# A change to a kernel

A Trainium2 kernel in raw Bass. Each change is traced through the code before it is run; then its result is given, and at the end why.

## The inputs

The reference program's inputs, by name, type and shape:

~~~text
x: float32 [4, 512, 256]
ctx_1024: float32 [4, 512, 256]
mask_Bx1xS2_ik0: int32 [4, 1, 512]
mask_BxSxS2_ik0: int32 [4, 512, 512]
L0_attn_Wq: float32 [256, 256]
L0_attn_bq: float32 [256]
L0_attn_Wk: float32 [256, 256]
L0_attn_bk: float32 [256]
L0_attn_Wv: float32 [256, 256]
L0_attn_bv: float32 [256]
L0_xattn_Wq: float32 [256, 256]
L0_xattn_bq: float32 [256]
L0_xattn_Wk: float32 [256, 256]
L0_xattn_bk: float32 [256]
L0_xattn_Wv: float32 [256, 256]
L0_xattn_bv: float32 [256]
L0_ffn_Wr: float32 [256, 8]
L0_ffn_br: float32 [8]
L0_ffn_W1: float32 [8, 256, 512]
L0_ffn_b1: float32 [8, 512]
L0_ffn_W2: float32 [8, 512, 256]
L0_ffn_b2: float32 [8, 256]
L1_attn_Wq: float32 [256, 256]
L1_attn_Wk: float32 [256, 256]
L1_attn_Wv: float32 [256, 256]
L1_attn_Wo: float32 [256, 256]
L1_xattn_Wq: float32 [256, 256]
L1_xattn_bq: float32 [256]
L1_xattn_Wk: float32 [256, 256]
L1_xattn_bk: float32 [256]
L1_xattn_Wv: float32 [256, 256]
L1_xattn_bv: float32 [256]
L1_xattn_Wo: float32 [256, 256]
L1_xattn_bo: float32 [256]
L1_ffn_Wqkv: float32 [6, 256, 3072]
L1_ffn_q_scale: float32 [6, 64]
L1_ffn_k_scale: float32 [6, 64]
L1_ffn_Wo: float32 [6, 1024, 256]
L1_ffn_ln_g: float32 [6, 256]
L1_ffn_ln_b: float32 [6, 256]
L1_ffn_W1: float32 [6, 256, 1364]
L1_ffn_b1: float32 [6, 1364]
L1_ffn_W2: float32 [6, 682, 256]
L1_ffn_b2: float32 [6, 256]
~~~

## The kernel

This version passes the check below. Parts that the changes do not touch are left out, as marked.

~~~python
from contextlib import ExitStack, contextmanager
import concourse.bass as bass
from concourse import mybir
P = 128
F32 = mybir.dt.float32
ALU = mybir.AluOpType
ACT = mybir.ActivationFunctionType
AX = mybir.AxisListType
PSUM_BANKS = 8
BANK = 512
LOWEST = -3.0e38
LN_EPS = 1e-5
MASKED = -1.0e30
class Psum:
    def __init__(self, shared, first=0):
        self.first = first
# ... lines 17 to 20 left out
        assert key not in self.bank, key
# ... lines 22 to 25 left out
    def ap(self, key):
        return self.tensor[:, self.bank[key], :]
    def sem_filled(self, key):
        return self.filled[self.bank[key]]
    def sem_drained(self, key):
        return self.drained[self.bank[key]]
# ... lines 32 to 39 left out
    def count(self, key, it):
        return self.start(key, it) + self.number[key]
class MlpStageWeights:
    def __init__(self, nc, ctx, shared, w, tabs):
        L, D, QKV = w["Wqkv"].shape
        INNER, HID, TB, DH = QKV // 3, w["W2"].shape[1], 4, 64
        KC, OC, HC = D // P, INNER // P, -(-HID // P)
        HREM = HID - (HC - 1) * P
        def sb(name, shape):
            return ctx.enter_context(nc.sbuf_tensor("f_" + name, shape, F32, side="right"))
        def sem(name):
            return shared["sems"].enter_context(nc.semaphore("f_" + name))
        self.source, self.tabs, self.HC, self.HREM, self.HID = w, tabs, HC, HREM, HID
# ... lines 53 to 56 left out
        self.b1a = sb("b1a", [P, HC])
        self.b1g = sb("b1g", [P, HC])
# ... lines 59 to 65 stand in the diff
        self.consts = sem("consts")
    def load_first(self, sp):
        sp.dma_start(self.rope[:], self.tabs["rope"]).then_inc(self.consts, 16)
        sp.dma_start(self.band[:], self.tabs["band"]).then_inc(self.consts, 16)
        self.load_attn(sp, 0)
        self.load_wo(sp, 0)
    def place_mlp(self, nc, ctx):
        _, KC, _ = self.wqkv.shape
        D = self.wo.shape[2]
        self.w1 = ctx.enter_context(nc.sbuf_tensor("f_w1", [P, KC, 2 * self.HID], F32))
        self.w2 = ctx.enter_context(nc.sbuf_tensor("f_w2", [P, self.HC, D], F32))
# ... lines 77 to 94 left out
def stage_l1_ffn(nc, shared, weights, before):
    ident, x_all = shared["ident"], shared["x"]
    w = weights.source
    L, D, QKV = w["Wqkv"].shape
    INNER = QKV // 3
    HID = w["W2"].shape[1]
    H, DH = 16, 64
    WINDOW = 64
    TB = 4
    NB = x_all.shape[1] // TB
# ... lines 105 to 108 left out
    HALF = INNER // 2
    G = H // 4
    QK_SCALE = 8.0
    with ExitStack() as ctx:
        def sb(name, shape):
            return ctx.enter_context(nc.sbuf_tensor("f_" + name, shape, F32))
        def sem(name):
            return shared["sems"].enter_context(nc.semaphore("f_" + name))
        tab = sb("tab", [P, TB, 4, DH])
# ... lines 118 to 120 left out
        qks, rope, band = weights.qks, weights.rope, weights.band
        w_attn, w_wo, w_ffn, consts = weights.w_attn, weights.w_wo, weights.w_ffn, weights.consts
# ... lines 123 to 127 left out
        ss = sb("ss", [P, 2, 4 * 8])
        rn = sb("rn", [P, 2, 4 * 8])
# ... lines 130 to 143 stand in the diff
        xnT = sb("xnT", [P, KC, TB * P])
        stat = sb("stat", [P, TB, 12])
        mv = sb("mv", [P, TB, 2])
        rstd = sb("rstd", [P, 2, TB])
# ... lines 148 to 153 stand in the diff
        xin_ready = sem("xin_ready")
        sq_ready = sem("sq_ready")
# ... lines 156 to 189 left out
        def iteration():
            yield from [("xs",), *project(0, range(6)), ("ln",), ("pow", 0), *project(1, (0, 1)), ("xn",)]
            yield from [("norm", 0), *project(1, range(2, 6)), ("pow", 1), ("tr", 0), ("xnt",)]
            for n in range(N + 3):
# ... lines 194 to 208 left out
                if 3 <= n:
                    yield ("pv", *divmod(n - 3, G))
            yield ("f2", 3)
            yield ("wo", TB - 1)
        ITS = L * NB
        phases = []
        every = list(iteration())
        for steps, first, end in (([("tab",), ("xt",)], -1, 0),
                                  ([step for step in every if step[0] not in MLP], 0, 1), (every, 1, ITS),
                                  ([step for step in every if step[0] in MLP], ITS, ITS + 1)):
            ps = Psum(shared, first)
            ring = {"p": 0, "t": 0}
# ... lines 221 to 227 stand in the diff
                    for i in range(2):
# ... lines 229 to 231 left out
                elif kind in ("qkv", "wo", "f2", "f1"):
# ... lines 233 to 236 left out
            phases.append((steps, ps, first, end))
        @contextmanager
        def each(engine, first, end):
            if end - first == 1:
                yield first
            else:
                with engine.Fori(first, end) as it:
# ... lines 244 to 256 stand in the diff
                if "attn" in which:
                    sp.wait_ge(w_attn, (l + 1) * 80)
                    sp.sem_inc(attn_weights, NB)
                if "wo" in which:
                    sp.wait_ge(w_wo, (l + 1) * 16)
                    sp.sem_inc(wo_weights, NB)
# ... lines 263 to 271 stand in the diff
                key = [step for step in every if step[0] == "qkv"][-1]
                sp.wait_ge(ps.sem_filled(key), ps.count(key, last))
                weights.load_attn(sp, l)
                key = ("wo", TB - 1)
# ... lines 276 to 285 stand in the diff
            def transposes(key, it, parts):
                pe.wait_ge(ps.sem_drained(key), ps.before(key, it))
                for n, (slot, src) in enumerate(parts):
                    mm = nc.tensor.transpose(ps.ap(key)[:, slot * P:(slot + 1) * P], src, ident[:])
                mm.then_inc(ps.sem_filled(key), 1)
            def wait_drained(key, it):
                pe.wait_ge(ps.sem_drained(key), ps.count(key, it))
            pe.wait_ge(pads, 1)
            for steps, ps, first, end in phases:
                with each(pe, first, end) as it:
                    for step in steps:
# ... lines 297 to 323 left out
                        elif kind == "s":
                            t, g = step[1:]
                            if g % 2 == 0:
                                wait_drained(("tr", t, g // 2), it)
                                wait_drained(("tr", t, 2 + g // 2), it)
# ... lines 329 to 366 stand in the diff
                            t = step[1]
# ... lines 368 to 380 left out
                        elif kind == "f1":
# ... lines 382 to 387 left out
                            for i in (1, 0):
                                key = step + (i,)
                                pe.wait_ge(ps.sem_drained(key), ps.before(key, it))
                                for c in range(KC):
                                    at = i * HID + ch * P
                                    mm = nc.tensor.matmul(ps.ap(key)[0:m, :], w1[:, c, at:at + m], xnT[:, c, :],
                                                          start=c == 0, stop=c == KC - 1)
                                mm.then_inc(ps.sem_filled(key), 1)
                        elif kind == "f2":
                            t = step[1]
                            pe.wait_ge(ps.sem_drained(step), ps.before(step, it))
                            for c in range(HC):
                                if t == 0:
                                    pe.wait_ge(h_ready, mlp_of(it) * HC + c + 1)
                                m = P if c < HC - 1 else HREM
# ... lines 403 to 417 stand in the diff
                act.wait_ge(ps.sem_filled(key), ps.count(key, it))
            act.wait_ge(pads, 1)
            for steps, ps, first, end in phases:
                with each(act, first, end) as it:
                    for step in steps:
                        kind = step[0]
                        if kind == "xt":
                            for c in range(KC):
                                key = ("xt", c)
                                wait_filled(key, it)
                                nc.scalar.copy(xsT[:, c, c:c + TB * P], ps.ap(key)).then_inc(ps.sem_drained(key), 1)
                        elif kind == "qkv":
                            t, i = step[1:]
                            if i < 4 and t >= 2:
                                old = ("tr", t - 2, i)
                                wait_filled(old, it)
# ... lines 434 to 439 left out
                            dst = raw[:, (4 * t + i) % 8, :] if i < 4 else v[:, t, (i - 4) * HALF:(i - 3) * HALF]
                            nc.scalar.copy(dst, ps.ap(step)).then_inc(ps.sem_drained(step), 1)
                        elif kind == "tr":
                            t = step[1]
                            for i in range(4):
                                key = step + (i,)
# ... lines 446 to 465 stand in the diff
                                key = ("o", t, g // 2)
# ... lines 467 to 469 left out
                                nc.scalar.copy(oT[:, 4 * (g // 2):4 * (g // 2) + 4, :],
# ... lines 471 to 490 left out
        @block.vector
        def _(dve):
            def wait_filled(key, it):
                dve.wait_ge(ps.sem_filled(key), ps.count(key, it))
            def wait_drained(key, it):
# ... lines 496 to 503 stand in the diff
            dve.wait_ge(consts, 32)
            dve.wait_ge(saved, 16)
            for steps, ps, first, end in phases:
                with each(dve, first, end) as it:
                    for step in steps:
                        kind = step[0]
                        if kind == "qkv":
# ... lines 511 to 530 left out
                            nc.vector.tensor_reduce(ss[:, t % 2, 8 * i:8 * i + 8], heads(sq[:, n % 2, :]), AX.X,
                                                    ALU.add).then_inc(ss_ready, 1)
# ... lines 533 to 537 left out
                        elif kind == "norm":
                            t = step[1]
                            dve.wait_ge(rn_ready, it * TB + t + 1)
                            nc.vector.tensor_scalar(rq8[:, t, :], rn[:, t % 2, 0:H], QK_SCALE, None, ALU.mult)
                            for i in range(2, 4):
# ... lines 543 to 545 left out
                                norm = rn[:, t % 2, 8 * i:8 * i + 8].unsqueeze(2).broadcast_to([P, 8, DH])
                                nc.vector.tensor_tensor(k, k, norm, ALU.mult).then_inc(qk_ready, 1)
                        elif kind == "s":
                            t, g = step[1:]
# ... lines 550 to 557 stand in the diff
                                dve.sem_inc(passed, 1)
# ... lines 559 to 567 stand in the diff
                                wait_drained(step + (i,), it)
# ... lines 569 to 576 stand in the diff
                            nc.vector.reciprocal(rs[:, t % 2, 4 * g:4 * g + 4],
                                                 sums[:, t % 2, 4 * g:4 * g + 4]).then_inc(rs_ready, 1)
# ... lines 579 to 585 stand in the diff
                            t = step[1]
                            if t == 0 and first > 0:
                                dve.wait_ge(x1b_ready, mlp_of(it) + 1)
                            wait_filled(step, it)
                            nc.vector.tensor_tensor(x1[:, t, :], ps.ap(step)[:, 0:D],
                                                    x_all[:, it % NB * TB + t, :],
                                                    ALU.add).then_inc(ps.sem_drained(step), 1)
                            if t == TB - 1:
                                wait_drained(step, it)
                                dve.sem_inc(x1_ready, 1)
                        elif kind == "ln":
# ... lines 597 to 603 left out
                            dve.sem_inc(passed, 1)
# ... lines 605 to 608 left out
                            nc.vector.tensor_scalar(rstd[:, 0, :], mv[:, :, 1], LN_EPS, None,
                                                    ALU.add).then_inc(eps_ready, 1)
# ... lines 611 to 618 left out
                        elif kind == "f1":
# ... lines 620 to 626 left out
                            nc.vector.scalar_tensor_tensor(
                                out=hT[0:m, ch, :], in0=ps.ap(step + (0,))[0:m], scalar=b1a[0:m, ch:ch + 1],
                                in1=hT[0:m, ch, :], op0=ALU.add, op1=ALU.mult).then_inc(h_ready, 1)
                            dve.wait_ge(h_ready, f * HC + ch + 1)
                            dve.sem_inc(ps.sem_drained(step + (0,)), 1)
                        elif kind == "f2":
# ... lines 633 to 636 left out
                            nc.vector.tensor_tensor(x_all[:, mlp_of(it) % NB * TB + t, :], ps.ap(step)[:, 0:D],
                                                    xn[:, t, :], ALU.add).then_inc(ps.sem_drained(step), 1)
                            if t == TB - 1:
                                wait_drained(step, it)
                                dve.sem_inc(x_ready, 1)
        @block.gpsimd
        def _(pool):
            pool.wait_ge(pads, 1)
            pool.wait_ge(consts, 32)
            def copy_x(it):
                nc.gpsimd.tensor_copy(xin[:], x_all[:, bass.ds(it % NB * TB, TB), :]).then_inc(xin_ready, 1)
            copy_x(0)
            pool.sem_inc(x_ready, NB - 1)
            for steps, ps, first, end in phases:
                with each(pool, first, end) as it:
                    for step in steps:
# ... lines 653 to 656 left out
                        elif kind == "tab":
                            pool.wait_ge(attn_weights, it + 2)
                            for i in range(4):
                                ins = nc.gpsimd.tensor_tensor(tab[:, :, i, :], rope[:, :, i, :],
                                                              qks[:, i:i + 1, :].broadcast_to([P, TB, DH]), ALU.mult)
                            ins.then_inc(tab_ready, 1)
                        elif kind == "qkv":
# ... lines 664 to 669 left out
                            nc.gpsimd.tensor_tensor(q, rot[:, n % 2, 0, :], rot[:, n % 2, 1, :],
                                                    ALU.add).then_inc(rope_done, 1)
# ... lines 672 to 681 left out
                        elif kind == "xnt":
                            for c in range(KC):
                                key = step + (c,)
                                pool.wait_ge(ps.sem_filled(key), ps.count(key, it))
                            pool.wait_ge(ffn_weights, mlp_of(it) + 1)
                            nc.gpsimd.tensor_tensor(xn[:], x1[:], b2[:].unsqueeze(1).broadcast_to([P, TB, D]),
                                                    ALU.add).then_inc(x1b_ready, 1)
class Norm:
    def __init__(self, nc, shared, ctx, stage, y):
        self.nc, self.y, self.x_all, self.half_pow = nc, y, shared["x"], shared["half_pow"]
        self.tiles = y.shape[1]
        def sb(name, shape):
            return ctx.enter_context(nc.sbuf_tensor(f"{stage}_{name}", shape, F32))
        def sem(name):
            return shared["sems"].enter_context(nc.semaphore(f"{stage}_{name}"))
# ... lines 697 to 705 left out
    def vector(self, dve, it):
# ... lines 707 to 711 left out
        dve.sem_inc(self.passed, 1)
# ... lines 713 to 716 left out
        nc.vector.tensor_scalar(self.rstd[:, 0, :], self.mv[:, :, 1], LN_EPS, None, ALU.add).then_inc(self.eps_ready, 1)
# ... lines 718 to 726 left out
def stage_wide_attention(nc, shared, stage, w, rope, cross):
    ident, x_all = shared["ident"], shared["x"]
    D = x_all.shape[2]
    TB = 4
    NB = x_all.shape[1] // TB
    S = TB * P
    KC = D // P
    scale = float(D) ** -0.5 if cross else 128.0 ** -0.5
    with ExitStack() as ctx:
        def sb(name, shape, dt=F32):
            return ctx.enter_context(nc.sbuf_tensor(f"{stage}_{name}", shape, dt))
        def sem(name):
            return shared["sems"].enter_context(nc.semaphore(f"{stage}_{name}"))
        ps = Psum(shared)
# ... lines 741 to 743 left out
        qT = sb("qT", [P, KC, S])
        kT = sb("kT", [P, KC, S])
        v = sb("v", [P, TB, D])
        prob = sb("prob", [P, 2, S])
        pT = sb("pT", [P, 2, S])
# ... lines 749 to 782 left out
        steps += [("pt", TB - 1), ("pv", TB - 1), ("ln",)]
        banks = {"xt": (0, 1), "q": (2, 3), "k": (0, 1), "v": (2, 3)}
        for step in steps:
# ... lines 786 to 791 left out
            elif kind == "pt":
                ps.fill(step, 0 + step[1] % 2)
# ... lines 794 to 800 stand in the diff
                return
            with sp.Fori(0, NB) as it:
# ... lines 803 to 806 left out
        @block.tensor
        def _(pe):
            def empty(key, it):
                pe.wait_ge(ps.sem_drained(key), ps.before(key, it))
            def drained(key, it):
                pe.wait_ge(ps.sem_drained(key), ps.count(key, it))
# ... lines 813 to 837 left out
                                mm = nc.tensor.matmul(ps.ap(key), w["W" + kind][:, c, e * P:(e + 1) * P],
                                                      (xT if kind == "q" else srcT)[:, c, :],
                                                      start=c == 0, stop=c == KC - 1)
# ... lines 841 to 922 left out
        def _(dve):
# ... lines 924 to 941 left out
            with dve.Fori(0, NB) as it:
                for step in steps:
                    kind = step[0]
                    if kind in ("q", "k"):
                        dst = qT if kind == "q" else kT
# ... lines 947 to 1002 left out
        def _(pool):
            pool.wait_ge(w["landed"], w["loads"])
            with pool.Fori(0, NB) as it:
# ... lines 1006 to 1008 left out
                for c in range(KC):
                    key = ("xt", c)
                    pool.wait_ge(ps.sem_filled(key), ps.count(key, it))
                nc.gpsimd.tensor_tensor(xb[:], xin[:], w["bv"][:].unsqueeze(1).broadcast_to([P, TB, D]),
                                        ALU.add).then_inc(xb_ready, 1)
                norm.gpsimd(pool, it)
def stage_moe(nc, shared, w):
    ident, x_all = shared["ident"], shared["x"]
    D = x_all.shape[2]
    TB = 4
    NB = x_all.shape[1] // TB
    S = TB * P
    KC = D // P
    E = w["Wr"].shape[2]
    HID = w["W1"].shape[3]
    HC = HID // P
    TOP_K = 2
    with ExitStack() as ctx:
        def sb(name, shape):
            return ctx.enter_context(nc.sbuf_tensor(f"m_{name}", shape, F32))
        def sem(name):
            return shared["sems"].enter_context(nc.semaphore(f"m_{name}"))
        ps = Psum(shared)
# ... lines 1032 to 1060 left out
        for step in steps:
# ... lines 1062 to 1071 left out
                ring["h"] += 1
            elif kind in ("o", "b2"):
# ... lines 1074 to 1080 stand in the diff
                pe.wait_ge(ps.sem_drained(key), ps.before(key, it))
            def drained(key, it):
                pe.wait_ge(ps.sem_drained(key), ps.count(key, it))
            pe.wait_ge(w["landed"], w["loads"])
            with pe.Fori(0, NB) as it:
# ... lines 1086 to 1136 left out
        def _(act):
            def filled(key, it):
                act.wait_ge(ps.sem_filled(key), ps.count(key, it))
            act.wait_ge(w["landed"], w["loads"])
            with act.Fori(0, NB) as it:
                for step in steps:
                    kind = step[0]
                    if kind == "xin":
                        key = ("b2", TB - 1)
                        act.wait_ge(ps.sem_drained(key), ps.last_time(key, it))
                        nc.scalar.copy(xin[:], x_all[:, bass.ds(it * TB, TB), :]).then_inc(xin_ready, 1)
                    elif kind == "xt":
                        for c in range(KC):
                            filled(step + (c,), it)
                            nc.scalar.copy(xT[:, c, :], ps.ap(step + (c,))).then_inc(ps.sem_drained(step + (c,)), 1)
# ... lines 1152 to 1232 left out
def stage_head_attention(nc, shared, stage, w, cross, preload=None):
    ident, x_all = shared["ident"], shared["x"]
    D = x_all.shape[2]
    TB = 4
    NB = x_all.shape[1] // TB
    S = TB * P
    KC = D // P
    H, DH, ROWS = 16, 16, 32
    HPC = P // ROWS
    QC = H // HPC
    scale = float(DH) ** -0.5
    with ExitStack() as ctx:
        def sb(name, shape, dt=F32):
            return ctx.enter_context(nc.sbuf_tensor(f"{stage}_{name}", shape, dt))
        def sem(name):
            return shared["sems"].enter_context(nc.semaphore(f"{stage}_{name}"))
        xin = sb("xin", [P, TB, D])
        xT = sb("xT", [P, KC, S])
        qT = sb("qT", [P, H, S])
        kT = sb("kT", [P, QC, S])
        v = sb("v", [P, TB, H, ROWS])
        prob = sb("prob", [P, 4, S])
        pT = sb("pT", [P, 2 * HPC, S])
# ... lines 1256 to 1312 left out
        phases = []
        for steps, first, end in ((project_next(), -1, 0), (list(batch(False, True)), 0, 1),
# ... lines 1315 to 1338 left out
            phases.append((steps, ps, first, end))
        @contextmanager
        def each(engine, first, end):
            if end - first == 1:
                yield first
            else:
                with engine.Fori(first, end) as it:
# ... lines 1346 to 1352 stand in the diff
                preload(sp)
# ... lines 1354 to 1359 left out
            with sp.Fori(1, NB) as b:
                sp.wait_ge(mask_ready, b)
                load(b)
        @block.tensor
        def _(pe):
            def empty(key, it):
                pe.wait_ge(ps.sem_drained(key), ps.before(key, it))
            def drained(key, it):
                pe.wait_ge(ps.sem_drained(key), ps.count(key, it))
            pe.wait_ge(w["landed"], w["loads"])
            for steps, ps, first, end in phases:
                with each(pe, first, end) as it:
                    for step in steps:
# ... lines 1373 to 1390 left out
                                mm = nc.tensor.matmul(ps.ap(step), w["W" + kind][:, c, e * P:(e + 1) * P],
                                                      (xT if kind == "q" else srcT)[:, c, :],
                                                      start=c == 0, stop=c == KC - 1)
# ... lines 1394 to 1424 left out
                        elif kind == "pv":
# ... lines 1426 to 1428 left out
                            okey = ("o", t)
                            if g == 0:
                                empty(okey, it)
                            for k in range(keys(t) // P):
                                for j in range(HPC):
                                    rows = slice(j * ROWS, (j + 1) * ROWS)
# ... lines 1435 to 1461 left out
        def copy_queries(waits, eng, ps, step, it):
# ... lines 1463 to 1466 left out
            for j in range(HPC):
                rows = slice(j * ROWS, (j + 1) * ROWS)
                out, src = qT[rows, HPC * e + j, :], ps.ap(step)[rows]
# ... lines 1470 to 1482 left out
        def _(act):
# ... lines 1484 to 1486 left out
            for steps, ps, first, end in phases:
                with each(act, first, end) as it:
                    for step in steps:
# ... lines 1490 to 1505 left out
                        elif kind == "s":
# ... lines 1507 to 1509 left out
                            pr = prob[:, n % 4, 0:keys(t)]
# ... lines 1511 to 1524 left out
        def _(dve):
# ... lines 1526 to 1530 left out
            for steps, ps, first, end in phases:
                with each(dve, first, end) as it:
                    for step in steps:
# ... lines 1534 to 1536 left out
                        elif kind == "v":
                            for i in range(2):
# ... lines 1539 to 1541 left out
                                src = ps.ap(key).rearrange("p (t h d) -> p t h d", t=2, d=DH)
# ... lines 1543 to 1618 left out
def mk_decoder(nc, ins, out):
    B, S, D = ins["x"].shape
    TILES = B * S // P
    scratch = nc.dram_tensor("x_before_mlp", [P, TILES, D], F32, kind="Internal").ap()
    with ExitStack() as ctx:
        def sb(c, name, shape, dt=F32):
            return c.enter_context(nc.sbuf_tensor(name, shape, dt))
# ... lines 1626 to 1630 left out
        landed = {n: ctx.enter_context(nc.semaphore("landed_" + n)) for n in ("x", "a0", "x0", "moe", "a1", "x1")}
        shared["sems"] = ctx
        for n in ("filled", "drained"):
            shared[n] = [ctx.enter_context(nc.semaphore(f"bank{b}_{n}")) for b in range(PSUM_BANKS)]
        shared["contents"] = [8] * PSUM_BANKS
        made = ctx.enter_context(nc.semaphore("made"))
        with ExitStack() as attention:
# ... lines 1638 to 1677 left out
            E, _, HID = ins["L0_ffn_W1"].shape
# ... lines 1679 to 1684 left out
            moe["W1"] = weight("moe", "W1", [P, E, KC, HID], ins["L0_ffn_W1"].rearrange("e (c p) n -> p e c n", p=P))
            moe["W2"] = weight("moe", "W2", [P, E, HID // P, D],
# ... lines 1687 to 1693 stand in the diff
                    sp.dma_start(x_all[:], ins["x"].rearrange("b (t p) d -> p (b t) d", p=P)
                                 ).then_inc(landed["x"], 16)
                    for st, dst, src in sorted(loads, key=lambda load: ORDER.index(load[0])):
                        sp.dma_start(dst, src).then_inc(landed[st], 16)
                    sp.wait_ge(landed["x"], 32)
                @block.vector
                def _(dve):
                    for bank in range(PSUM_BANKS):
                        dve.sem_inc(shared["filled"][bank], 8)
                        dve.sem_inc(shared["drained"][bank], 8)
# ... lines 1704 to 1716 left out
def stage_final(nc, shared, scratch, out):
    x_all = shared["x"]
    _, TILES, D = x_all.shape
    TB = 4
    NB = TILES // TB
    with ExitStack() as ctx:
        x_old = ctx.enter_context(nc.sbuf_tensor("x_old", [P, TILES, D], F32))
        y = ctx.enter_context(nc.sbuf_tensor("z_y", [P, TILES, D], F32))
        norm = Norm(nc, shared, ctx, "z", y)
        old_landed = ctx.enter_context(nc.semaphore("z_old_landed"))
# ... lines 1727 to 1733 stand in the diff
                sp.wait_ge(norm.x_ready, 1)
                sp.dma_start(out_v, x_all[:]).then_inc(stored, 16)
                sp.wait_ge(stored, 16)
            @block.vector
            def _(dve):
                dve.wait_ge(old_landed, 16)
                nc.vector.tensor_tensor(y[:], x_old[:], x_all[:], ALU.add).then_inc(summed, 1)
                dve.wait_ge(summed, 1)
                norm.vector(dve, 0)
            @block.gpsimd
            def _(pool):
                norm.gpsimd(pool, 0)
def tables():
    import numpy as np
    f32 = np.float32
    S, D, E, DH = 512, 256, 8, 64
# ... lines 1750 to 1758 left out
    t["causal"] = tiled(np.where(k > q, -1e10, 0.0))
    t["before"] = np.where(np.arange(E)[None] < np.arange(E)[:, None], 1.0, 0.0)
    half = np.arange(0, DH, 2, dtype=f32)
    freq = (f32(1.0) / f32(10000.0) ** (half / f32(DH))).astype(f32)
    ang = np.concatenate([pos[:, None] * freq[None]] * 2, -1).astype(f32)
    base = ((half + f32(0.4 * DH)) / f32(1.4 * DH)).astype(f32)
    power = ((pos - S // 2) / 32).astype(f32)
    sc = (base[None] ** power[:, None]).astype(f32)
    sc = np.concatenate([sc, sc], -1)
    sign = np.where(np.arange(DH) < DH // 2, -1, 1).astype(f32)
    cos, sin = np.cos(ang), np.sin(ang) * sign
# ... lines 1770 to 1778 stand in the diff
    a = {n: np.asarray(v) for n, v in inputs.items()}
# ... lines 1780 to 1782 left out
    def columns(v, chunks):
        out = np.zeros(v.shape[:-1] + (chunks * P,), v.dtype)
        out[..., :v.shape[-1]] = v
        return out.reshape(v.shape[:-1] + (chunks, P)).swapaxes(-1, -2)
    def spaced(v):
        out = np.zeros(v.shape[:-1] + (D // 16, 32), v.dtype)
# ... lines 1789 to 1834 left out
~~~

## The check

Each version is built for the chip and then run in the instruction-level simulator with its race detector on. The run must end, and the outputs must be finite and agree with the reference within bounds. A version can fail by a data race, a semaphore race, a deadlock, NaN or inf, wrong values, a read of memory that it has not written, or a refusal by the build. The simulator fills memory that was never written with NaN and refuses most reads of bytes that still belong to an earlier tile.

## Change 1, to the kernel above

~~~diff
--- before.py
+++ after.py
@@ -59,7 +59,7 @@
         self.b2 = sb("b2", [P, D])
         self.qks = sb("qks", [P, 4, DH])
         self.rope = sb("rope", [P, TB, 4, DH])
-        self.band = sb("band", [P, 2, 2 * P])
+        self.band = sb("band", [P, 2, P])
         self.w_attn = sem("w_attn")
         self.w_wo = sem("w_wo")
         self.w_ffn = sem("w_ffn")
@@ -130,14 +130,15 @@
         half_pow = sb("half_pow", [P, 4 * 8])
         rq8 = sb("rq8", [P, TB, H])
         qT = sb("qT", [P, H // 2, P])
-        kT = sb("kT", [P, H // 2, (TB + 1) * P])
+        kT = sb("kT", [P, H // 2, TB * P])
         v = sb("v", [P, TB, INNER])
-        prob = sb("prob", [P, 12, 2 * P])
+        v_near = sb("v_near", [P, TB, INNER])
+        prob = sb("prob", [P, 12, P])
         mx = sb("mx", [P, 2, H])
         nb = sb("nb", [P, 2, H])
         sums = sb("sums", [P, 2, H])
         rs = sb("rs", [P, 2, H])
-        pT = sb("pT", [P, 4, BANK])
+        pT = sb("pT", [P, 2, BANK])
         oT = sb("oT", [P, OC, P])
         xs = sb("xs", [P, TB, P])
         xn = sb("xn", [P, TB, D])
@@ -148,6 +149,7 @@
         x1 = sb("x1", [P, TB, D])
         hT = sb("hT", [P, HC, TB * P])
         pads = sem("pads")
+        near_ready = sem("near_ready")
         saved = sem("saved")
         passed = sem("passed")
         tab_ready = sem("tab_ready")
@@ -221,7 +223,7 @@
             for step in steps:
                 kind = step[0]
                 if kind in ("xt", "tr", "xnt", "pt"):
-                    for i in range(4 if kind == "tr" else 2):
+                    for i in range({"tr": 4, "pt": 1}.get(kind, 2)):
                         ps.fill(step + (i,), 2 + ring["t"] % 2)
                         ring["t"] += 1
                 elif kind == "s":
@@ -244,13 +246,20 @@
                     yield it
         def mlp_of(it):
             return it - 1
-        def unseen(t):
-            return P - WINDOW if t else P
+        W = WINDOW
+        def key_blocks(ap, t, half):
+            blocks = ap.rearrange("p (k j) -> p k j", j=W)
+            if half:
+                return blocks[:, 2 * t:2 * t + 2, :]
+            if t:
+                return blocks[:, 2 * t - 1:2 * t + 1, :][:, ::-1, :]
+            return blocks[:, 0:2 * TB:2 * TB - 1, :]
         NQ = 4 * TB
         NG = G * TB
+        NNEAR = 2 * TB - 1
         def heads(ap):
             return ap.rearrange("p (h d) -> p h d", d=DH)
-        block = ctx.enter_context(nc.Block())
+        block = ctx.enter_context((print("SBUF left", nc.sbuf_bytes_remaining() if callable(nc.sbuf_bytes_remaining) else nc.sbuf_bytes_remaining), nc.Block())[1])
         @block.sync
         def _(sp):
             def announce(l, which=("attn", "wo", "ffn")):
@@ -263,9 +272,18 @@
                 if "ffn" in which:
                     sp.wait_ge(w_ffn, (l + 1) * 128)
                     sp.sem_inc(ffn_weights, NB)
+            def copy_near(ps, it):
+                for t in range(TB):
+                    key = ("qkv", t, 5)
+                    sp.wait_ge(ps.sem_drained(key), ps.count(key, it))
+                    sp.dma_start(v_near[0:W, t, :], v[0:W, t, :]).then_inc(near_ready, 16)
+                    if t + 1 < TB:
+                        sp.dma_start(v_near[W:P, t + 1, :], v[W:P, t, :]).then_inc(near_ready, 16)
             weights.load_ffn(sp, 0)
             sp.dma_start(before, x_all[:]).then_inc(saved, 16)
             announce(0)
+            for it in range(NB):
+                copy_near(phases[min(it, 1) + 1][1], it)
             ps = phases[2][1]
             with sp.Fori(1, L) as l:
                 last = l * NB - 1
@@ -276,10 +294,13 @@
                 sp.wait_ge(ps.sem_filled(key), ps.count(key, last))
                 weights.load_wo(sp, l)
                 announce(l, ("attn", "wo"))
+                copy_near(ps, l * NB)
                 key = ("f2", TB - 1)
                 sp.wait_ge(ps.sem_drained(key), ps.count(key, last + 1))
                 weights.load_ffn(sp, l)
                 announce(l, ("ffn",))
+                for b in range(1, NB):
+                    copy_near(ps, l * NB + b)
             sp.sem_inc(attn_weights, 1)
         @block.tensor
         def _(pe):
@@ -329,38 +350,43 @@
                             for i in range(2):
                                 key = step + (i,)
                                 pe.wait_ge(ps.sem_drained(key), ps.before(key, it))
-                                rows = slice(i * DH, (i + 1) * DH)
-                                for n in range(2):
-                                    mm = nc.tensor.matmul(ps.ap(key)[:, n * 2 * P + unseen(t):(n + 1) * 2 * P],
-                                                          qT[rows, 2 * g + n, :],
-                                                          kT[rows, 2 * g + n, t * P + unseen(t):(t + 2) * P],
-                                                          start=True, stop=True)
-                                mm.then_inc(ps.sem_filled(key), 1)
+                            for n in range(2):
+                                for half in range(2):
+                                    for i in range(2):
+                                        key = step + (i,)
+                                        rows = slice(i * DH, (i + 1) * DH)
+                                        asks = slice(half * W, (half + 1) * W)
+                                        mm = nc.tensor.matmul(ps.ap(key)[asks, n * P:(n + 1) * P],
+                                                              qT[rows, 2 * g + n, asks],
+                                                              key_blocks(kT[rows, 2 * g + n, :], t, half),
+                                                              start=True, stop=True)
+                                        if n == half == 1:
+                                            mm.then_inc(ps.sem_filled(key), 1)
                         elif kind == "pt":
                             t, g = step[1:]
                             pe.wait_ge(prob_ready, it * NG + t * G + g + 1)
-                            for i in range(2):
-                                parts = [(2 * n + k, prob[:, (4 * (t * G + g) + 2 * i + n) % 12, k * P:(k + 1) * P])
-                                         for n in range(2) for k in range(2) if t or k]
-                                transposes(step + (i,), it, parts)
+                            transposes(step + (0,), it, [(n, prob[:, (4 * (t * G + g) + n) % 12, :])
+                                                         for n in range(4)])
                         elif kind == "pv":
                             t, g = step[1:]
                             okey = ("o", t, g // 2)
                             if g % 2 == 0:
                                 pe.wait_ge(ps.sem_drained(okey), ps.before(okey, it))
+                            if g == 0:
+                                pe.wait_ge(near_ready, (it * NNEAR + min(2 * (t + 1), NNEAR)) * 16)
+                            wait_drained(("pt", t, g, 0), it)
                             for i in range(2):
-                                wait_drained(("pt", t, g, i), it)
                                 pair = 2 * g + i
-                                slot = (2 * (t * G + g) + i) % 4
-                                for k in range(2):
+                                for half in range(2):
                                     for n in range(2):
                                         h = 2 * pair + n
-                                        if t or k:
-                                            mm = nc.tensor.matmul(
-                                                ps.ap(okey)[n * DH:(n + 1) * DH, pair % 4 * P:(pair % 4 + 1) * P],
-                                                v[:, t - 1 + k, h * DH:(h + 1) * DH],
-                                                pT[:, slot, (2 * n + k) * P:(2 * n + k + 1) * P],
-                                                start=(k == 0 or t == 0), stop=k == 1, skip_group_check=True)
+                                        at = (2 * i + n) * P + half * W
+                                        mm = nc.tensor.matmul(
+                                            ps.ap(okey)[n * DH:(n + 1) * DH,
+                                                        pair % 4 * P + half * W:pair % 4 * P + (half + 1) * W],
+                                            (v if half else v_near)[:, t, h * DH:(h + 1) * DH],
+                                            pT[:, (t * G + g) % 2, at:at + W],
+                                            start=True, stop=True, skip_group_check=True)
                             if g % 2 == 1:
                                 mm.then_inc(ps.sem_filled(okey), 1)
                         elif kind == "wo":
@@ -403,15 +429,11 @@
                                 mm = nc.tensor.matmul(ps.ap(step)[:, 0:D], hT[0:m, c, t * P:(t + 1) * P],
                                                       w2[0:m, c, :], start=c == 0, stop=c == HC - 1)
                             mm.then_inc(ps.sem_filled(step), 1)
-        def evacuate_probs(eng, copy, ps, step, it, i):
+        def evacuate_probs(eng, copy, ps, step, it):
             t, g = step[1:]
-            n = t * G + g
-            key = step + (i,)
+            key = step + (0,)
             eng.wait_ge(ps.sem_filled(key), ps.count(key, it))
-            first = 0 if t else 1
-            src = ps.ap(key).rearrange("p (n k q) -> p n k q", n=2, k=2)[:, :, first:2, :]
-            dst = pT[:, (2 * n + i) % 4, :].rearrange("p (n k q) -> p n k q", n=2, k=2)[:, :, first:2, :]
-            copy(dst, src).then_inc(ps.sem_drained(key), 1)
+            copy(pT[:, (t * G + g) % 2, :], ps.ap(key)).then_inc(ps.sem_drained(key), 1)
         @block.scalar
         def _(act):
             def wait_filled(key, it):
@@ -446,20 +468,20 @@
                                 wait_filled(key, it)
                                 src = ps.ap(key).rearrange("p (n q) -> p n q", q=P)
                                 n = 4 * (i % 2)
-                                dst = qT[:, n:n + 4, :] if i < 2 else kT[:, n:n + 4, (t + 1) * P:(t + 2) * P]
+                                dst = qT[:, n:n + 4, :] if i < 2 else kT[:, n:n + 4, t * P:(t + 1) * P]
                                 nc.scalar.copy(dst, src).then_inc(ps.sem_drained(key), 1)
                         elif kind == "e":
                             t, g = step[1:]
                             act.wait_ge(nb_ready, it * NG + t * G + g + 1)
                             for n in range(4):
                                 h = 4 * g + n
-                                pr = prob[:, (4 * (t * G + g) + n) % 12, unseen(t):]
+                                pr = prob[:, (4 * (t * G + g) + n) % 12, :]
                                 ex = nc.scalar.activation(pr, pr, ACT.Exp, bias=nb[:, t % 2, h:h + 1],
                                                           scale=rq8[:, t, h:h + 1],
                                                           accum_out=sums[:, t % 2, h:h + 1])
                             ex.then_inc(exp_ready, 1)
-                        elif kind == "pt":
-                            evacuate_probs(act, nc.scalar.copy, ps, step, it, 0)
+                        elif kind == "pt" and step[2] % 2 == 0:
+                            evacuate_probs(act, nc.scalar.copy, ps, step, it)
                         elif kind == "pv":
                             t, g = step[1:]
                             if g % 2 == 1:
@@ -496,8 +518,8 @@
                 dve.wait_ge(ps.sem_drained(key), ps.count(key, it))
             def evac(out, in_):
                 return nc.vector.tensor_copy(out, in_)
-            nc.vector.memset(kT[:, :, 0:P], 0.0)
-            nc.vector.memset(prob[:, :, 0:P - WINDOW], 0.0)
+            nc.vector.memset(kT[:, :, (TB - 1) * P:TB * P], 0.0)
+            nc.vector.memset(v_near[:, 0, :], 0.0)
             nc.vector.memset(xsT[:, 1, 0:1], 0.0)
             nc.vector.memset(xs[0:1, 0, :], 0.0)
             nc.vector.memset(half_pow[:], -0.5).then_inc(pads, 1)
@@ -550,8 +572,7 @@
                             n = t * G + g
                             if n >= 3:
                                 old = ("pt", (n - 3) // G, (n - 3) % G)
-                                for i in range(2):
-                                    wait_filled(old + (i,), it)
+                                wait_filled(old + (0,), it)
                             for i in range(2):
                                 key = step + (i,)
                                 wait_filled(key, it)
@@ -559,9 +580,9 @@
                                 for j in range(2):
                                     h = 4 * g + 2 * j + i
                                     red = nc.vector.tensor_tensor_reduce(
-                                        prob[:, (4 * n + 2 * j + i) % 12, unseen(t):],
-                                        ps.ap(key)[:, j * 2 * P + unseen(t):(j + 1) * 2 * P],
-                                        band[:, min(t, 1), unseen(t):], 1.0, LOWEST, ALU.add, ALU.max,
+                                        prob[:, (4 * n + 2 * j + i) % 12, :],
+                                        ps.ap(key)[:, j * P:(j + 1) * P],
+                                        band[:, min(t, 1), :], 1.0, LOWEST, ALU.add, ALU.max,
                                         mx[:, t % 2, h:h + 1])
                                 red.then_inc(ps.sem_drained(key), 1)
                             for i in range(2):
@@ -569,8 +590,8 @@
                             nc.vector.scalar_tensor_tensor(
                                 out=nb[:, t % 2, 4 * g:4 * g + 4], in0=mx[:, t % 2, 4 * g:4 * g + 4], scalar=-1.0,
                                 in1=rq8[:, t, 4 * g:4 * g + 4], op0=ALU.mult, op1=ALU.mult).then_inc(nb_ready, 1)
-                        elif kind == "pt":
-                            evacuate_probs(dve, evac, ps, step, it, 1)
+                        elif kind == "pt" and step[2] % 2 == 1:
+                            evacuate_probs(dve, evac, ps, step, it)
                         elif kind == "r":
                             t, g = step[1:]
                             dve.wait_ge(exp_ready, it * NG + t * G + g + 1)
@@ -579,7 +600,7 @@
                             dve.wait_ge(rs_ready, it * NG + t * G + g + 1)
                             for n in range(4):
                                 h = 4 * g + n
-                                pr = prob[:, (4 * (t * G + g) + n) % 12, unseen(t):]
+                                pr = prob[:, (4 * (t * G + g) + n) % 12, :]
                                 ins = nc.vector.tensor_scalar(pr, pr, rs[:, t % 2, h:h + 1], None, ALU.mult)
                             ins.then_inc(prob_ready, 1)
                         elif kind == "wo":
@@ -794,7 +815,7 @@
             elif kind == "pv":
                 ps.fill(step, 6 + step[1] % 2)
         ps.finish(shared, NB)
-        block = ctx.enter_context(nc.Block())
+        block = ctx.enter_context((print("SBUF left", nc.sbuf_bytes_remaining() if callable(nc.sbuf_bytes_remaining) else nc.sbuf_bytes_remaining), nc.Block())[1])
         @block.sync
         def _(sp):
             if not cross:
@@ -1074,7 +1095,7 @@
                 ps.fill(step, (6, 7, 2, 3)[ring["o"] % 4])
                 ring["o"] += 1
         ps.finish(shared, NB)
-        block = ctx.enter_context(nc.Block())
+        block = ctx.enter_context((print("SBUF left", nc.sbuf_bytes_remaining() if callable(nc.sbuf_bytes_remaining) else nc.sbuf_bytes_remaining), nc.Block())[1])
         @block.tensor
         def _(pe):
             def empty(key, it):
@@ -1346,7 +1367,7 @@
                     yield it
         def keys(t):
             return S if cross else (t + 1) * P
-        block = ctx.enter_context(nc.Block())
+        block = ctx.enter_context((print("SBUF left", nc.sbuf_bytes_remaining() if callable(nc.sbuf_bytes_remaining) else nc.sbuf_bytes_remaining), nc.Block())[1])
         @block.sync
         def _(sp):
             if preload:
@@ -1687,7 +1708,7 @@
                                ins["L0_ffn_W2"].rearrange("e (c p) n -> p e c n", p=P))
             for st, d in (("a0", a0), ("x0", x0), ("moe", moe), ("a1", a1), ("x1", x1)):
                 d["landed"], d["loads"] = landed[st], 16 * sum(1 for s, _, _ in loads if s == st)
-            with nc.Block() as block:
+            with (print("SBUF left", nc.sbuf_bytes_remaining() if callable(nc.sbuf_bytes_remaining) else nc.sbuf_bytes_remaining), nc.Block())[1] as block:
                 @block.sync
                 def _(sp):
                     sp.dma_start(ident[:], ins["ident"]).then_inc(landed["x"], 16)
@@ -1727,7 +1748,7 @@
         summed = ctx.enter_context(nc.semaphore("z_summed"))
         stored = ctx.enter_context(nc.semaphore("z_stored"))
         out_v = out.rearrange("b (t p) d -> p (b t) d", p=P)
-        with nc.Block() as block:
+        with (print("SBUF left", nc.sbuf_bytes_remaining() if callable(nc.sbuf_bytes_remaining) else nc.sbuf_bytes_remaining), nc.Block())[1] as block:
             @block.sync
             def _(sp):
                 sp.dma_start(x_old[:], scratch).then_inc(old_landed, 16)
@@ -1770,9 +1791,11 @@
     inv_sc = (f32(1.0) / sc).astype(f32)
     t["rope"] = np.stack([cos * sc, sin * sc, cos * inv_sc, sin * inv_sc], 1).reshape(S // P, P, 4, DH).transpose(
         1, 0, 2, 3)
-    p, j = np.arange(P)[:, None], np.arange(2 * P)[None]
-    near = (P + p - j >= 0) & (P + p - j <= 64)
-    t["band"] = np.stack([np.where(near & (j >= P), 0.0, -1e30), np.where(near, 0.0, -1e30)], 1)
+    p, j = np.arange(P)[:, None], np.arange(P)[None]
+    row, col = p % 64, j % 64
+    own = (j < 64) == (p < 64)
+    near = np.where(own, col <= row, col >= row)
+    t["band"] = np.stack([np.where(near & (own | (p >= 64)), 0.0, -1e30), np.where(near, 0.0, -1e30)], 1)
     return {n: np.ascontiguousarray(a, dtype=f32) for n, a in t.items()}
 def lay_out(inputs):
     import numpy as np
~~~

### Trace

1. Hunks in order.
- `band` goes to [P,2,P].
- `kT` loses one 128-column slot. `v_near` is new, `prob` rows are halved, and `pT` goes from 4 slots to 2.
- Semaphore `near_ready` is new.
- `pt` fills one bank per step instead of two, on banks 2 and 3.
- `unseen` gives way to `key_blocks`, with `NNEAR` = 7.
- SP gets `copy_near`, called for layer 0 and inside the layer loop.
- PE `s`, `pt` and `pv` are rewritten, `s` and `pv` in halves of 64 queries.
- `evacuate_probs` handles a whole bank, by ACT for even g and by DVE for odd g.
- The `kT` write index is shifted. The memsets, DVE masks and widths follow. The host `band` is rebuilt.
- Six `nc.Block()` sites gain a print.

2. Space, per partition. `v_near` adds 4*1024*4 = 16384 bytes. `kT` gives back 8*128*4 = 4096, `prob` 12*128*4 = 6144, `pT` 2*512*4 = 4096 and `band` 2*128*4 = 1024, together 15360. Growth is 1024 bytes. Many allocations are left out, so the total cannot be formed. It is a small residual risk.

3. Do the key blocks match the mask? For t=0, half=0, `blocks[:, 0:8:7]` gives blocks 0 and 7. Columns 0..63 are the own block, and columns 64..127 get -1e30 because `own | (p >= 64)` is false. For t=2, half=0, blocks 3 and 4 are reversed to 4, 3: own first, then previous. For half=1, blocks 2t and 2t+1 put the previous block first, and `own = (j < 64) == (p < 64)` agrees. The distance to the previous block is 64+row-col, so `col >= row` is exactly the 64 limit. The values match the old window.

4. Is block 7 ever unwritten or racing? In iteration 0 the memset of `kT[:, :, (TB-1)*P:TB*P]` covers it, and PE waits on `pads`. Later it holds finite data from the previous batch's t=3. ACT rewrites it at `tr` 3 after `wait_filled`. The exact place of `tr` 3 among the steps is left out. Batch t=0 scores must precede it on PE for safety, and the Trainium skill says matmuls complete in program order.

5. Score matmuls. Key i receives only row tile i (`rows` = 64i), so two row tiles never write one bank. The halves write output partitions 0..63 and 64..127, which are different quadrants. Each is a lone `start=True` product, so clearing the bits of a neighbour loses no sum. The increment sits on n=half=1, the last product for each i. The head for column n is 4g+2n+i, and DVE reads `2 * j + i`, the same head. The moving operand is three-dimensional with a negative block step. Its step of -64 elements stays in one partition, while the builder's acceptance of that slice against a flat output is not shown.

6. `pt` and `pT`. `(n, prob[... + n) % 12])` for n=0..3 fills 4*128 = 512 columns, one bank. `pv` reads `at = (2*i+n)*P + half*W`, head 4g+2i+n, consistent. The old slots `(2n+i)%4` also allowed two groups alive, so `(t*G+g)%2` keeps the same reuse distance. Both evacuators wait for `sem_filled`, and `wait_drained(("pt", t, g, 0), it)` covers either engine. DVE reuses `prob` after pt(n-3) is filled. The per-iteration fills on banks 2 and 3 are 16+2+16 = 34, with counts derived from the fill list.

7. Contents of `v_near`. Half 0 of tile t needs v block 2t on partitions 0..63 and block 2t-1 on 64..127. `v_near[0:W, t]` and `v_near[W:P, t + 1]` supply both. For t=0 the upper rows come from the memset. That memset also covers rows 0..63, but SP waits for a drain that ACT gives only after `pads`, so the DMA comes later.

8. Reuse across batches. Can a DMA for batch 1 overwrite `v_near` still read by batch 0? SP waits for `("qkv", t, 5)` drained in batch 1. That follows its PE product, which follows batch 0's `pv` products in PE order. Can ACT overwrite `v` while a batch 0 DMA still reads it? PE at t=3 waits for 7*16 = 112, the total of everything issued by then, so all seven have landed before batch 1's products. Both directions close, the second at this full count.

9. SP order for deadlock. Layer 0 runs `copy_near` for all batches. Then comes the last `qkv` fill, `load_attn`, the last `wo`, `load_wo`, the announcement and `copy_near(ps, l*NB)`. Only then does it wait for `f2` 3 of iteration last+1, which lies after that iteration's `pv` steps. The ffn announcement precedes the remaining copies. No cycle appears in the printed lines.

10. Now the partial counts of `near_ready`. Batch 0 issues D1 (0:W, tile 0), D2 (W:P, tile 1), D3 (0:W, tile 1), D4 (W:P, tile 2), D5, D6, D7, each +16. PE at t=0 waits for min(2,7)*16 = 32, at t=1 for 64, at t=2 for 96, at t=3 for 112. Is D3 held back until D1 and D2 have landed? SP's only wait between them is `sp.wait_ge(ps.sem_drained(key), ps.count(key, it))` with key ("qkv",1,5). That drain needs neither `near_ready` nor `pv`. In the iteration, `project(1, range(2, 6))` stands before the loop that reaches `pv` at n=3, so D3 and D4 are normally already issued when PE reaches the wait for 32.

11. Could the shared SP queue order them? The Trainium skill's DMA page says completion is not FIFO per issuing engine, and that two DMAs in flight on one semaphore can let an earlier DMA's threshold be met by the later one's increments. So D3 can supply the last 16 in place of D1. `v_near[0:W, 0]` would then be read by `pv` while D1 still writes it. In later batches the base is it*112 and the same happens at it*112+32, +64 and +96.

12. Is there another wait covering it? Waiting for 2(t+1) rather than 2t+1 adds one DMA to the count but does not stop later ones counting. The other printed multi-load waits, such as `w_attn` at (l+1)*80, `consts` at 32 and `landed["x"]` at 32, take the whole issued total. This is the new intermediate threshold with later increments unordered against it.

13. Weighing. Masks, heads, slots and PSUM tiles agree. The lesser risks are the reversed moving access pattern and 1 KiB of space, neither decidable here. The ranking fault is the wait `near_ready >= it*112 + 32`, which different DMAs can meet. It is a structural ambiguity on every batch and is expected to be reported as a semaphore race, ahead of the data race that it allows. A pass remains possible if the detector takes DMAs of one queue as ordered.

Verdict before the run: it fails with a semaphore race (chance of passing: 27 in 100).

### Result

The version failed with a semaphore race.

~~~text
SemaphoreRace: PE (I-13569) waits for semaphore $214 f_near_ready >= 32, which can be met by SP (I-13176) (incremented it to 16), SP (I-13177) (incremented it to 32) and also by SP (I-13182) (incremented it to 80), SP (I-13183) (incremented it to 96): on hardware the wait may pass after either.
~~~

## Trying a fix

Steps 10 and 11 found it: PE's threshold 32 is met by I-13176 and I-13177, yet the unordered copies I-13182 and I-13183, raising f_near_ready to 80 and 96, can supply increments too. SP must see each tile's group landed before issuing the next; this needs no extra semaphore.

~~~diff
--- before.py
+++ after.py
@@ -280,4 +280,5 @@
                     if t + 1 < TB:
                         sp.dma_start(v_near[W:P, t + 1, :], v[W:P, t, :]).then_inc(near_ready, 16)
+                    sp.wait_ge(near_ready, (it * NNEAR + min(2 * (t + 1), NNEAR)) * 16)
             weights.load_ffn(sp, 0)
             sp.dma_start(before, x_all[:]).then_inc(saved, 16)
~~~

The totals after the groups are 32, 64, 96 and 112 above it * 112, exactly PE's thresholds, so every later increment follows the counted ones. SP waits only for copies it has already issued, so no cycle is added, and no space is used. What remains is a hidden second fault: the order of tr 3 against the first scores, which rests on left-out lines, or a numeric slip in the new halves. A pass is more likely than not. Chance of passing: 73 in 100.

The patched version passed the check.

The run confirms the ordering and that no second fault shows in this check; the patched version was not run on a chip. The patch cures the fault and gives up the overlap of one tile's copies with SP's next issues. "SP must see each tile's group landed" is too strong: a semaphore per destination tile, awaited at its full total, would also close it. The forecast's doubt about `tr` 3 rests on left-out lines. No other printed place shows the slip.

## Why change 1 failed

The rule that decides the case is on the Trainium skill's DMA page: completion is not FIFO per issuing engine, and DMAs in flight on one semaphore can fill each other's count. A later increment is safe when it is ordered after the wait or after the increments that the wait counted. Before the change `pv` read `v` itself, so no DMA and no partial count stood between them.

A chip would be harmed too: `pv` could read `v_near` before its copy has landed.

The trace in hindsight. The forecast was right. Steps 10 and 11 decided it. Step 11 used the copy to 48 as its example, while the message names those to 80 and 96; the cause is the same.

The result settles step 13's doubt whether DMAs of one queue count as ordered: for this wait on their shared semaphore they do not. It also settles that the space of step 2 and the reversed moving operand of step 5 were accepted by the build, since instructions ran. The patched version keeps both and passed, with values within bounds. Step 4 rested on the left-out place of `tr` 3, and step 10 partly on left-out loop lines. Step 6's total of 34 fills is not supported: it leaves out the two `xt` fills on the same banks, which each batch needs and which can stand only in the left-out loop lines. The counts come from the fill list, so the forecast does not depend on it.

To carry over. When a change adds several DMAs that increment one semaphore, check for each wait that every increment it does not count is ordered after the wait or after the increments that it counted, even when one engine issues all the DMAs. A wait for the full total that can have been issued by then meets this; an intermediate threshold meets it where, for example, the issuer waits for that same count, or for the waiting engine to have passed its wait, before it issues more. Otherwise separate semaphores, each awaited at its own full total, do it.
